# A change to a kernel

A Trainium2 kernel in raw Bass. Each change is traced through the code before it is run; then its result is given, and at the end why.

## The kernel

This version passes the check below. Parts that the changes do not touch are left out, as marked.

~~~python
from contextlib import ExitStack
import concourse.bass as bass
from concourse import mybir
ALU = mybir.AluOpType
ACT = mybir.ActivationFunctionType
AX = mybir.AxisListType
F32 = mybir.dt.float32
BF16 = mybir.dt.bfloat16
I32 = mybir.dt.int32
P = 128
B, T, D = 32, 256, 256
NT = T // P
KD = D // P
LATENT = 64
def linear_attention(nc, res, ident, x_in, wthT, wphT, wgT, prefetch):
    L2 = 2 * LATENT
    with ExitStack() as ctx:
        def sb(name, shape, dt=F32):
            return ctx.enter_context(nc.sbuf_tensor("A_" + name, shape, dt))
        def psum(name, shape):
            return ctx.enter_context(nc.psum_tensor("A_" + name, shape, F32))
        def sem(name):
            return ctx.enter_context(nc.semaphore("A_" + name))
# ... lines 24 to 26 left out
        xT = sb("xT", [P, KD, T])
# ... lines 28 to 37 left out
        weights, x_loaded, xn_ready, xT_done, xT_ready, tp_done, tp_ready = map(
            sem, "weights x_loaded xn_ready xT_done xT_ready tp_done tp_ready".split())
        tT_done, tT_ready, u_done, u_ready, v_done, v_ready, out_done, out_added = map(
# ... lines 41 to 54 left out
        def _(pool):
            def copy_x(b, i):
                if i is not None:
                    pool.wait_ge(u_done, b - 1)
                nc.gpsimd.tensor_copy(xn[:, b % 2 if i is None else i], res[:, b]).then_inc(xn_ready, 1)
# ... lines 60 to 129 left out
        def _(act):
            def copy_x(b):
                act.wait_ge(xT_done, b + 1)
                nc.scalar.activation(xT[:], ps_xT[:], ACT.Copy).then_inc(xT_ready, 1)
            def copy_theta(b):
                act.wait_ge(tT_done, b + 1)
                act.wait_ge(out_done, b)
                nc.scalar.activation(thetaT[:], ps_tT[0:LATENT], ACT.Copy).then_inc(tT_ready, 1)
            def copy_u(b):
                act.wait_ge(u_done, b + 1)
                nc.scalar.activation(u[:], ps_u[:], ACT.Copy).then_inc(u_ready, 1)
            def copy_v(b):
                act.wait_ge(v_done, b + 1)
                nc.scalar.activation(v[:], ps_v[:], ACT.Copy, scale=D ** -0.5).then_inc(v_ready, 1)
# ... lines 144 to 153 left out
        def _(dve):
# ... lines 155 to 157 left out
            def add_out(b):
                dve.wait_ge(out_done, b + 1)
                nc.vector.tensor_tensor(res[:, b], res[:, b], ps_out[:], ALU.add).then_inc(out_added, 1)
            copy_tp(0, 0)
            copy_tp(1, 1)
            add_out(0)
            copy_tp(2, 0)
            with dve.Fori(1, B // 2 - 1) as j:
                for i in range(2):
                    add_out(j * 2 + (i - 1))
                    copy_tp(j * 2 + (i + 1), 1 - i)
            add_out(B - 3)
            copy_tp(B - 1, 1)
# ... lines 171 to 181 stand in the diff
    sp.dma_start(w["bo"][:], i["L0_xattn_bo"].rearrange("(a n) -> a n", a=1).partition_broadcast(P)).then_inc(w_loaded, 16)
def cross_attention(nc, res, ident, half, eps, ctxT, ctx_loaded, w, w_loaded):
# ... lines 184 to 226 stand in the diff
        @block.gpsimd
        def _(pool):
            def norm_scale(b):
                pool.wait_ge(aggr, b + 1)
                nc.gpsimd.tensor_tensor(veps[:], mv[:, :, 1], eps[:], ALU.add).then_inc(var_eps, 1)
                pool.wait_ge(var_eps, b + 1)
                nc.gpsimd.tensor_tensor(rstd[:], veps[:], half[:], ALU.pow).then_inc(rstd_ready, 1)
            def keep_residual(b):
                pool.wait_ge(xn_ready, b + 1)
# ... lines 236 to 444 stand in the diff
                for t in range(NT):
                    last = nc.vector.bn_stats(st[:, t], res[:, b, t])
                last.then_inc(stats, 1)
                dve.wait_ge(stats, b + 1)
                dve.sem_inc(stats_seen)
                for t in range(NT):
                    last = nc.vector.bn_aggr(mv[:, t], st[:, t])
                last.then_inc(aggr, 1)
            def norm_apply(b):
                dve.wait_ge(rstd_ready, b + 1)
                dve.wait_ge(xT_done, b)
                dve.wait_ge(resid_ready, b)
                for t in range(NT):
# ... lines 458 to 515 stand in the diff
    NB = NTOK // T
    with ExitStack() as ctx:
        def sb(name, shape, dt=F32):
            return ctx.enter_context(nc.sbuf_tensor("C_" + name, shape, dt))
        def psum(name, shape):
            return ctx.enter_context(nc.psum_tensor("C_" + name, shape, F32))
# ... lines 522 to 538 left out
        xT = sb("xT", [P, KD, NTOK])
# ... lines 540 to 545 left out
        def sem(name):
            return ctx.enter_context(nc.semaphore("C_" + name))
        in_loaded, gu_loaded0, gu_loaded1, dn_loaded0, dn_loaded1, step, stats, aggr, var_eps, rstd_ready, xn_ready = map(
            sem, "in_loaded gu_loaded0 gu_loaded1 dn_loaded0 dn_loaded1 step stats aggr var_eps rstd_ready xn_ready".split())
        xT_done, xT_ready, coef_ready, cT_done, cT_ready, bias_done, acc_init = map(
            sem, "xT_done xT_ready coef_ready cT_done cT_ready bias_done acc_init".split())
        h_done, h_read, sig_ready, inter_step, inter_ready, d_done, d_read = map(
            sem, "h_done h_read sig_ready inter_step inter_ready d_done d_read".split())
# ... lines 554 to 727 left out
def retention_weights(nc, ctx):
    shapes = {"wqk": [P, KD, 2 * D], "wvg": [P, KD, 2 * D], "wgt": [P, KD, RET_H], "wo": [P, KD, D], "upto": [P, P],
# ... lines 730 to 737 left out
def gated_retention(nc, res, ident, half, eps, w, w_loaded, prefetch):
    H, HD, U = RET_H, RET_D, RET_U
    HT = H // 2
    with ExitStack() as ctx:
        def sb(name, shape, dt=F32):
            return ctx.enter_context(nc.sbuf_tensor("D_" + name, shape, dt))
        def psum(name, shape):
            return ctx.enter_context(nc.psum_tensor("D_" + name, shape, F32))
        wqk, wvg, wgt, wo, upto, after, head_mask, block_mask, sel, nsel = (w[k] for k in (
# ... lines 747 to 763 left out
        xT = sb("xT", [P, KD, T])
# ... lines 765 to 783 left out
        kT = sb("kT", [P, NT, 2, P])
# ... lines 785 to 790 left out
        oT = sb("oT", [P, 2, T])
# ... lines 792 to 801 left out
        ps_s = psum("ps_s", [P, 2, 512])
# ... lines 803 to 808 left out
        set_ready, stats, seen, aggr, var_eps, rstd_ready, xn_ready, resid_ready = map(
            sem, "set_ready stats seen aggr var_eps rstd_ready xn_ready resid_ready".split())
        xT_done, qk_done, vg_done, z_done, bc_done, bcT_done, qkT_done, qdT_done = map(
            sem, "xT_done qk_done vg_done z_done bc_done bcT_done qkT_done qdT_done".split())
        e_done, s_done, st_done, av_done, o_done, yT_done, w_done = map(
            sem, "e_done s_done st_done av_done o_done yT_done w_done".split())
        xT_ready, qk_raw, vg_raw, ssq_ready, ze_ready, zl_ready, dec_ready, qkT_ready, qdT_ready = map(
            sem, "xT_ready qk_raw vg_raw ssq_ready ze_ready zl_ready dec_ready qkT_ready qdT_ready".split())
        exp_ready, oT_ready, osq_ready, o_ready, eg_ready, yT_ready, norm_step = map(
            sem, "exp_ready oT_ready osq_ready o_ready eg_ready yT_ready norm_step".split())
        z_step, z_ready, ld_ready, f_step, f_ready, qk_ready, v_ready, att_raw, state_ready, oss_ready = map(
            sem, "z_step z_ready ld_ready f_step f_ready qk_ready v_ready att_raw state_ready oss_ready".split())
        y_step, y_ready, sg_step, sg_ready, res_ready = map(sem, "y_step y_ready sg_step sg_ready res_ready".split())
# ... lines 822 to 855 left out
            def keep_residual(b):
                pool.wait_ge(xn_ready, b + 1)
                nc.gpsimd.tensor_copy(res[:, b], xn[:]).then_inc(resid_ready, 1)
# ... lines 859 to 1101 left out
            def exponential(b, n):
                act.wait_ge(e_done, b * U + n + 1)
                nc.scalar.activation(dexp[:, n % 2], ps_e[:].rearrange("p a n -> p (a n)"), ACT.Exp).then_inc(exp_ready, 1)
            def copy_x(b):
                act.wait_ge(xT_done, b + 1)
                nc.scalar.activation(xT[:].rearrange("p k t -> p (k t)"), ps_f[0][:], ACT.Copy).then_inc(xT_ready, 1)
# ... lines 1108 to 1138 left out
            def copy_oT(b):
                act.wait_ge(av_done, b * U + U)
                nc.scalar.activation(oT[:], ps_oT[:], ACT.Copy).then_inc(oT_ready, 1)
# ... lines 1142 to 1288 left out
            def add_out(b):
                dve.wait_ge(resid_ready, b + 1)
                dve.wait_ge(w_done, b + 1)
                nc.vector.tensor_tensor(res[:, b], res[:, b], ps_f[0][:].rearrange("p (t d) -> p t d", t=NT), ALU.add)\
                    .then_inc(res_ready, 1)
# ... lines 1294 to 1341 left out
    shapes = {"bq": [P, KD], "bk": [P, KD], "wqT": [P, KD, D], "wk": [P, D], "wv": [P, D], "bv": [S, D]}
# ... lines 1343 to 1351 left out
    S = w["bv"].shape[0]
    sp.dma_start(w["bv"][:], i["L1_xattn_bv"].rearrange("(a n) -> a n", a=1).partition_broadcast(S)).then_inc(w_loaded, 16)
def cross_attention_and_tokens(nc, res, ident, ctxT, w, w_loaded, logits, gammaT, betaT, gateT, x5_d, out):
    S = ctxT.shape[2]
# ... lines 1356 to 1359 left out
        def sb(name, shape, dt=F32):
            return ctx.enter_context(nc.sbuf_tensor("E_" + name, shape, dt))
        def psum(name, shape):
            return ctx.enter_context(nc.psum_tensor("E_" + name, shape, F32))
        def sem(name):
            return ctx.enter_context(nc.semaphore("E_" + name))
        wqT, wk, wv, bq, bk, bv = (w[k] for k in ("wqT", "wk", "wv", "bq", "bk", "bv"))
# ... lines 1367 to 1380 left out
        xT = sb("xT", [P, KD, T])
        ctx_cur = sb("ctx_cur", [P, S])
        kT = sb("kT", [P, KD, S])
# ... lines 1384 to 1386 left out
        prob = sb("prob", [P, NT, S])
        rsum = sb("rsum", [P, NT])
        rinv = sb("rinv", [P, NT])
        pT = sb("pT", [S, NT, P])
# ... lines 1391 to 1397 left out
        ps_s = psum("ps_s", [P, 512])
        ps_p = psum("ps_p", [P, 512])
# ... lines 1400 to 1403 left out
        set_ready, bias_ready, stats, seen, aggr, var_eps, rstd_ready, xn_ready, resid_ready, ctx_ready = map(
            sem, "set_ready bias_ready stats seen aggr var_eps rstd_ready xn_ready resid_ready ctx_ready".split())
        xT_done, k_done, kq_done, v_done, s_done, pT_done, o_done, nT_done, l_done = map(
            sem, "xT_done k_done kq_done v_done s_done pT_done o_done nT_done l_done".split())
        xT_ready, k_ready, kq_ready, v_ready, max_ready, exp_ready, pT_ready, inv_ready, res_ready = map(
            sem, "xT_ready k_ready kq_ready v_ready max_ready exp_ready pT_ready inv_ready res_ready".split())
# ... lines 1410 to 1433 left out
            def stage_context(b):
                pool.wait_ge(v_done, b)
                nc.gpsimd.tensor_copy(ctx_cur[:], ctxT[:, b]).then_inc(ctx_ready, 1)
            def norm_scale(n, lo, hi):
                pool.wait_ge(aggr, n + 1)
                nc.gpsimd.tensor_tensor(veps[:, lo:hi], mv[:, lo:hi, :, 1], eps[:, lo:hi], ALU.add).then_inc(var_eps, 1)
                pool.wait_ge(var_eps, n + 1)
                nc.gpsimd.tensor_tensor(rstd[:, lo:hi], veps[:, lo:hi], half[:, lo:hi], ALU.pow).then_inc(rstd_ready, 1)
# ... lines 1442 to 1453 left out
            def keep_residual(b):
                pool.wait_ge(xn_ready, b + 1)
                nc.gpsimd.tensor_copy(res[:, b], xn[:]).then_inc(resid_ready, 1)
# ... lines 1457 to 1484 left out
            def project_k(b):
                pe.wait_ge(ctx_ready, b + 1)
                for m in range(KD):
                    last = nc.tensor.matmul(k_out[:, m], wk[:, m * P:(m + 1) * P], ctx_cur[:], start=True, stop=True)
                last.then_inc(k_done, 1)
# ... lines 1490 to 1495 left out
            def project_v(b):
                pe.wait_ge(v_ready, b)
                nc.tensor.matmul(ps_v[0:S, 0:D], ctx_cur[:], wv[:], start=True, stop=True).then_inc(v_done, 1)
# ... lines 1499 to 1507 left out
            def transpose_probs(b):
                pe.wait_ge(exp_ready, b * NT + NT)
                for t in range(NT):
                    last = nc.tensor.transpose(ps_p[0:S, t * P:(t + 1) * P], prob[:, t], ident[:])
                last.then_inc(pT_done, 1)
# ... lines 1513 to 1560 left out
            def copy_x(b):
                act.wait_ge(xT_done, b + 1)
                nc.scalar.activation(xT[:], ps_x[:], ACT.Copy).then_inc(xT_ready, 1)
            def copy_k(b):
                act.wait_ge(k_done, b + 1)
                for m in range(KD):
                    last = nc.scalar.activation(kT[:, m], k_out[:, m], ACT.Identity, bias=bk[:, m:m + 1])
                last.then_inc(k_ready, 1)
# ... lines 1569 to 1571 left out
            def exponential(b):
                act.wait_ge(max_ready, b + 1)
                for t in range(NT):
                    nc.scalar.activation(prob[:, t], s_out[:, t], ACT.Exp, bias=nmx[:, t:t + 1],
                                         accum_out=rsum[:, t:t + 1]).then_inc(exp_ready, 1)
            def copy_pT(b):
                act.wait_ge(pT_done, b + 1)
                nc.scalar.activation(pT[:].rearrange("s t i -> s (t i)"), ps_p[0:S, 0:NT * P], ACT.Copy).then_inc(pT_ready, 1)
# ... lines 1580 to 1628 left out
            def copy_v(b):
                dve.wait_ge(v_done, b + 1)
                nc.vector.tensor_tensor(v[:], ps_v[0:S, 0:D], bv[:], ALU.add).then_inc(v_ready, 1)
# ... lines 1632 to 1689 left out
def route(nc, ones, logits, before, table, capacity, xg, prefetch):
# ... lines 1691 to 1694 left out
    with ExitStack() as ctx:
        def sb(name, shape, dt=F32):
            return ctx.enter_context(nc.sbuf_tensor("G_" + name, shape, dt))
# ... lines 1698 to 1705 left out
        first = sb("first", [P, NTILE])
# ... lines 1707 to 1710 left out
        prob = sb("prob", [P, NTILE])
# ... lines 1712 to 1723 left out
        head = sb("head", [P, 2, NTILE], BF16)
# ... lines 1725 to 1752 left out
        def _(pe):
# ... lines 1754 to 1756 left out
            def place(i, u, first=False, last=False):
                pe.wait_ge(match_ready, i + 1)
                for c in range(TI):
                    mm = nc.tensor.matmul(ps_place[:, c, 0:PARTS * E], match[:, u, c * P:(c + 1) * P], content[:, i],
# ... lines 1761 to 1837 left out
def moe_ffn(nc, ident, half, gammaT, betaT, table, x5_d, xg, wi, wo, w_in, wi_d, wo_d, out, capacity):
    E, _, I = wi_d.shape
# ... lines 1840 to 1842 left out
    rows = out.rearrange("b t d -> (b t) d")
    with ExitStack() as ctx:
        def sb(name, shape, dt=F32):
            return ctx.enter_context(nc.sbuf_tensor("H_" + name, shape, dt))
        def psum(name, shape):
            return ctx.enter_context(nc.psum_tensor("H_" + name, shape, F32))
        def sem(name):
# ... lines 1850 to 1865 left out
        stats, seen, aggr, var_eps, rstd_ready, ng_ready, xT_done, tok_ready, h_done, h_ready, d_done, sum_ready, fin_ready = map(
# ... lines 1867 to 1876 left out
        def _(pool):
            def norm_scale(n, eps):
# ... lines 1879 to 1987 left out
        def _(dve):
# ... lines 1989 to 2005 left out
            def after(e, u, n, first):
                for t in range(TI):
                    dve.wait_ge(d_done, e * TI + 2 * (t // 2) + 2)
                    nc.vector.scalar_tensor_tensor(xg[:, u, t], ps_d[t // 2][:, t % 2], slots[:, u, t, 1:2].bitcast(F32), xg[:, u, t],
                                                   ALU.mult, ALU.add).then_inc(sum_ready, 1)
                dve.wait_ge(sum_ready, e * TI + TI)
# ... lines 2012 to 2033 left out
def program(nc, i, out):
    with ExitStack() as ctx:
        res = ctx.enter_context(nc.sbuf_tensor("res", [P, B, NT, D], F32))
        ident = ctx.enter_context(nc.sbuf_tensor("ident", [P, P], F32))
        ones = ctx.enter_context(nc.sbuf_tensor("ones", [P, P], F32))
        half = ctx.enter_context(nc.sbuf_tensor("half", [P, NT], F32))
        eps = ctx.enter_context(nc.sbuf_tensor("eps", [P, NT], F32))
        ctxT = ctx.enter_context(nc.sbuf_tensor("ctxT", [P, B, i["ctxT"].shape[2]], F32))
        set_ready = ctx.enter_context(nc.semaphore("set_ready"))
        ctx_loaded = ctx.enter_context(nc.semaphore("ctx_loaded"))
        with nc.Block() as block:
            @block.gpsimd
            def _(pool):
                nc.gpsimd.memset(half[:], -0.5)
                nc.gpsimd.memset(eps[:], 1e-5)
                nc.gpsimd.memset(ones[:], 1.0).then_inc(set_ready, 1)
                pool.wait_ge(set_ready, 1)
# ... lines 2051 to 2057 stand in the diff
            linear_attention(nc, res, ident, i["x"], i["L0_attn_W_thetaT"], i["L0_attn_W_phiT"], i["L0_attn_W_gT"], prefetch_cross)
            cross_attention(nc, res, ident, half, eps, ctxT, ctx_loaded, w, w_loaded)
        NTOK, E = B * T, i["L1_ffn_wi"].shape[0]
        before = ctx.enter_context(nc.sbuf_tensor("before", [P, P], F32))
        gateT = ctx.enter_context(nc.sbuf_tensor("gateT", [P, KD, E], F32))
        gammaT = ctx.enter_context(nc.sbuf_tensor("gammaT", [P, KD], F32))
        betaT = ctx.enter_context(nc.sbuf_tensor("betaT", [P, KD], F32))
        table = ctx.enter_context(nc.sbuf_tensor("table", [P, E * CAPACITY // P, 2], I32))
        logits = ctx.enter_context(nc.sbuf_tensor("logits", [P, NTOK // P, E], F32))
        with ExitStack() as single:
# ... lines 2068 to 2077 left out
            with ExitStack() as retention:
                w, w_loaded = retention_weights(nc, retention)
# ... lines 2080 to 2087 left out
        I = wi_d.shape[2]
        xg = ctx.enter_context(nc.sbuf_tensor("xg", [P, 2, CAPACITY // P, D], F32))
        wi = ctx.enter_context(nc.sbuf_tensor("wi", [P, 2, KD, I], F32))
        wo = ctx.enter_context(nc.sbuf_tensor("wo", [P, 2, I // P, D], F32))
        w_in = [ctx.enter_context(nc.semaphore(f"w_in{u}")) for u in range(2)]
        def prefetch_experts(sp):
            for e in range(2):
                load_experts(sp, wi, wo, w_in, wi_d, wo_d, e, e)
        route(nc, ones, logits, before, table, CAPACITY, xg, prefetch_experts)
        moe_ffn(nc, ident, half, gammaT, betaT, table, x5_d, xg, wi, wo, w_in, wi_d, wo_d, out, CAPACITY)
CAPACITY = 512
def kernel(**inputs):
    import ml_dtypes
    import numpy as np
    import concourse.bacc as bacc
# ... lines 2103 to 2110 stand in the diff
        arrays[k] = given[k]
    w, bias = given["L0_ffn_gate_up_proj"], given["L0_ffn_gate_up_proj_bias"]
    arrays["L0_ffn_gate_up"] = np.concatenate([w[..., ::2], w[..., 1::2]], -1)
    arrays["L0_ffn_gate_up_bias"] = np.concatenate([bias[:, ::2], bias[:, 1::2]], -1).reshape(len(bias), -1, P).transpose(2, 0, 1)
    for k in ("L1_xattn_bq", "L1_xattn_Wk", "L1_xattn_bk", "L1_xattn_Wv", "L1_xattn_bv", "L1_ffn_ln_gamma", "L1_ffn_ln_beta",
              "L1_ffn_wi", "L1_ffn_wo"):
        arrays[k] = given[k]
    arrays["L1_xattn_WqT"], arrays["L1_ffn_gateT"] = given["L1_xattn_Wq"].T, given["L1_ffn_gate_weight"].T
    arrays["L1_attn_wqk"] = np.concatenate([given["L1_attn_Wq"], given["L1_attn_Wk"]], 1)
# ... lines 2120 to 2122 left out
    row, col = np.arange(P)[:, None], np.arange(P)[None, :]
# ... lines 2124 to 2132 left out
    arrays = {k: np.ascontiguousarray(a) for k, a in arrays.items()}
# ... lines 2134 to 2138 left out
~~~

## The check

Each version is built for the chip and then run in the instruction-level simulator with its race detector on. The run must end, and the outputs must be finite and agree with the reference within bounds. A version can fail by a data race, a semaphore race, a deadlock, NaN or inf, wrong values, a read of memory that it has not written, or a refusal by the build. The simulator fills memory that was never written with NaN and refuses most reads of bytes that still belong to an earlier tile. The race detector takes semaphore waits and drains, with what follows from them, as order. Queue order serves between TensorE's matmuls and transposes, except in the row-tile case below; on another engine it does not order a compute instruction's write after an earlier compute instruction's read, whatever the distance. It also counts as data races, when nothing orders them, two engines on one PSUM bank and 32-partition quadrant, reads included; two matmuls from different row tiles of one tiling mode into one bank and quadrant; and two Pool instructions in which different Q7 cores both read or both write the same 16 partitions, the cores being counted from each operand's start partition. A wait on an engine's compute instruction covers its earlier compute instructions. Most reads of SBUF or PSUM bytes last written under another tensor's name are refused, padding included.

## Change 1, to the kernel above

~~~diff
--- before.py
+++ after.py
@@ -171,11 +171,11 @@
             add_out(B - 2)
             add_out(B - 1)
 def cross_attention_weights(nc, ctx, inner):
-    shapes = {"wq": [P, KD, inner], "wk": [P, inner], "wv": [P, inner], "wo": [P, inner // P, D], "bo": [P, D]}
+    shapes = {"wqT": [P, inner // P, D], "wk": [P, inner], "wv": [P, inner], "wo": [P, inner // P, D], "bo": [P, D]}
     w = {k: ctx.enter_context(nc.sbuf_tensor("B_" + k, shape, F32)) for k, shape in shapes.items()}
     return w, ctx.enter_context(nc.semaphore("B_w_loaded"))
 def load_cross_attention_weights(sp, w, w_loaded, i):
-    sp.dma_start(w["wq"][:], i["L0_xattn_Wq"].rearrange("(k p) n -> p k n", p=P)).then_inc(w_loaded, 16)
+    sp.dma_start(w["wqT"][:], i["L0_xattn_WqT"].rearrange("(m p) n -> p m n", p=P)).then_inc(w_loaded, 16)
     sp.dma_start(w["wk"][:], i["L0_xattn_Wk"]).then_inc(w_loaded, 16)
     sp.dma_start(w["wv"][:], i["L0_xattn_Wv"]).then_inc(w_loaded, 16)
     sp.dma_start(w["wo"][:], i["L0_xattn_Wo"].rearrange("(k p) n -> p k n", p=P)).then_inc(w_loaded, 16)
@@ -184,43 +184,47 @@
     H, HD, S = 16, 64, ctxT.shape[2]
     INNER = H * HD
     MT = INNER // P
-    HU = 8
-    HB = 4
-    UNITS = [(g, t) for g in range(H // HU) for t in range(NT)]
-    U = len(UNITS)
+    Q = 4
+    HQ = H // Q
+    KB = 3
+    G = 32
+    U = T // (2 * G)
+    GROUPS = [range(0, 3), range(3, 6), range(6, 8)]
+    STEPS = [(k, g) for k in range(KD) for g in range(3)]
+    NA = len(STEPS)
     with ExitStack() as ctx:
         def sb(name, shape, dt=F32):
             return ctx.enter_context(nc.sbuf_tensor("B_" + name, shape, dt))
         def psum(name, shape):
             return ctx.enter_context(nc.psum_tensor("B_" + name, shape, F32))
-        wq, wk, wv, wo, bo = (w[k] for k in ("wq", "wk", "wv", "wo", "bo"))
+        wqT, wk, wv, wo, bo = (w[k] for k in ("wqT", "wk", "wv", "wo", "bo"))
         st = sb("st", [P, NT, 6])
         mv = sb("mv", [P, NT, 2])
         veps = sb("veps", [P, NT])
         rstd = sb("rstd", [P, NT])
         xn = sb("xn", [P, NT, D])
-        xT = sb("xT", [P, KD, T])
-        ctx_cur = sb("ctx_cur", [P, S])
-        qT = sb("qT", [P, MT, T])
-        kT = sb("kT", [P, MT, S])
-        v = sb("v", [S, INNER])
-        mx = sb("mx", [P, 2, HU])
-        prob = sb("prob", [P, 2, HU * S])
-        rsum = sb("rsum", [P, U, HU])
-        rinv = sb("rinv", [P, U, HU])
-        pT = sb("pT", [S, 2, HU, P])
+        xT = sb("xT", [P, 2, KD, T])
+        ctx_k = sb("ctx_k", [P, 2, S])
+        ctx_v = sb("ctx_v", [P, KB * G])
+        kT = sb("kT", [P, MT, 2, S])
+        xk = sb("xk", [P, 2, KD, H, S])
+        v = sb("v", [P, 2, KB, HQ, HD])
+        mx = sb("mx", [P, 2, 2 * HQ])
+        prob = sb("prob", [P, 2, 2, HQ, KB * G])
+        rsum = sb("rsum", [P, U, 2 * HQ])
+        rinv = sb("rinv", [P, U, 2 * HQ])
+        pT = sb("pT", [P, KB, HQ, T])
         oT = sb("oT", [P, MT, T])
         ps_s = [psum(f"ps_s{i}", [P, 2, 512]) for i in range(2)]
-        ps_p = [psum(f"ps_p{i}", [P, 512]) for i in range(2)]
-        ps_m = [psum(f"ps_m{i}", [P, 512]) for i in range(2)]
+        ps_m = psum("ps_m", [P, 4, 512])
         def sem(name):
             return ctx.enter_context(nc.semaphore("B_" + name))
-        stats, stats_seen, aggr, var_eps, rstd_ready, xn_ready, resid_ready, ctx_ready = map(
-            sem, "stats stats_seen aggr var_eps rstd_ready xn_ready resid_ready ctx_ready".split())
-        s_done, pT_done, av_done, q_done, k_done, v_done, xT_done, w_done = map(
-            sem, "s_done pT_done av_done q_done k_done v_done xT_done w_done".split())
-        exp_ready, pT_ready, oT_ready, q_ready, k_ready, v_ready, xT_ready = map(
-            sem, "exp_ready pT_ready oT_ready q_ready k_ready v_ready xT_ready".split())
+        stats, stats_seen, aggr, var_eps, rstd_ready, xn_ready, resid_ready, ctxk_ready, ctxv_ready, pads_ready = map(
+            sem, "stats stats_seen aggr var_eps rstd_ready xn_ready resid_ready ctxk_ready ctxv_ready pads_ready".split())
+        s_done, av_done, xk_done, k_done, v_done, xT_done, w_done = map(
+            sem, "s_done av_done xk_done k_done v_done xT_done w_done".split())
+        exp_ready, pT_ready, oT_ready, xk_ready, k_ready, v_ready, xT_ready = map(
+            sem, "exp_ready pT_ready oT_ready xk_ready k_ready v_ready xT_ready".split())
         max_ready, sub_ready, sum_ready, inv_ready, prob_ready, res_ready = map(
             sem, "max_ready sub_ready sum_ready inv_ready prob_ready res_ready".split())
         block = ctx.enter_context(nc.Block())
@@ -236,209 +240,259 @@
                 for t in range(NT):
                     last = nc.gpsimd.tensor_tensor(res[:, b, t], xn[:, t], bo[:], ALU.add)
                 last.then_inc(resid_ready, 1)
-            def stage_context(b):
-                pool.wait_ge(v_done, b * 2)
-                nc.gpsimd.tensor_copy(ctx_cur[:], ctxT[:, b]).then_inc(ctx_ready, 1)
+            def stage_keys(j, b, first=False):
+                if not first:
+                    pool.wait_ge(k_done, j * 3)
+                nc.gpsimd.tensor_copy(ctx_k[:], ctxT[:, b:b + 2] if first else ctxT[:, bass.ds(b, 2)]).then_inc(ctxk_ready, 1)
+            def stage_values(b, first=False):
+                if not first:
+                    pool.wait_ge(v_done, b * 2)
+                nc.gpsimd.tensor_copy(ctx_v[:, 0:S], ctxT[:, b]).then_inc(ctxv_ready, 1)
+            def batch(b, first=False):
+                stage_values(b, first)
+                norm_scale(b)
+                keep_residual(b)
+            nc.gpsimd.memset(ctx_v[:], 0.0).then_inc(pads_ready, 1)
+            nc.gpsimd.memset(prob[:], 0.0).then_inc(pads_ready, 1)
             pool.wait_ge(w_loaded, 80)
             pool.wait_ge(ctx_loaded, 16)
-            with pool.Fori(0, B) as b:
-                stage_context(b)
-                norm_scale(b)
-                keep_residual(b)
+            pool.wait_ge(pads_ready, 2)
+            stage_keys(0, 0, first=True)
+            batch(0, first=True)
+            with pool.Fori(0, B // 2 - 1) as j:
+                stage_keys(j + 1, j * 2 + 2)
+                batch(j * 2 + 1)
+                batch(j * 2 + 2)
+            batch(B - 1)
         @block.tensor
         def _(pe):
-            def scores(b, n):
-                g, t = UNITS[n]
-                for h in range(HU):
-                    r = h % 2 * HD
-                    m = g * HU // 2 + h // 2
-                    last = nc.tensor.matmul(ps_s[n % 2][:, h % 2, h // 2 * S:(h // 2 + 1) * S],
-                                            qT[r:r + HD, m, t * P:(t + 1) * P], kT[r:r + HD, m],
-                                            start=True, stop=True)
-                last.then_inc(s_done, 1)
-            def transpose_probs(b, n):
-                pe.wait_ge(prob_ready, b * U + n + 1)
-                for h in range(HU):
-                    if h % HB == 0 and n % 2:
-                        pe.wait_ge(pT_ready, b * 2 * U + 2 * n + h // HB - 1)
-                    last = nc.tensor.transpose(ps_p[h // HB][0:S, h % HB * P:(h % HB + 1) * P],
-                                               prob[:, n % 2, h * S:(h + 1) * S], ident[:])
-                    if h % HB == HB - 1:
-                        last.then_inc(pT_done, 1)
-            def values(b, n, bank):
-                pe.wait_ge(pT_ready, b * 2 * U + 2 * n + 2)
-                for h in range(HU):
-                    head = UNITS[n][0] * HU + h
-                    r = h % 2 * HD
-                    last = nc.tensor.matmul(ps_m[bank][r:r + HD, h // 2 * P:(h // 2 + 1) * P], v[:, head * HD:(head + 1) * HD],
-                                            pT[:, n % 2, h % 2 * HB + h // 2], start=True, stop=True)
-                last.then_inc(av_done, 1)
             def transpose_x(b, bank):
                 pe.wait_ge(xn_ready, b + 1)
                 for k in range(KD):
                     for t in range(NT):
-                        last = nc.tensor.transpose(ps_m[bank][:, k * T + t * P:k * T + (t + 1) * P],
+                        last = nc.tensor.transpose(ps_m[:, bank, k * T + t * P:k * T + (t + 1) * P],
                                                    xn[:, t, k * P:(k + 1) * P], ident[:])
                 last.then_inc(xT_done, 1)
-            def project_q(b, c, bank):
-                for m in range(2):
+            def project_k(g, bank):
+                for i, m in enumerate(GROUPS[g]):
+                    last = nc.tensor.matmul(ps_m[:, bank, i * 2 * S:(i + 1) * 2 * S], wk[:, m * P:(m + 1) * P],
+                                            ctx_k[:].rearrange("p b s -> p (b s)"), start=True, stop=True)
+                last.then_inc(k_done, 1)
+            def fold_keys(n, banks):
+                k, g = STEPS[n]
+                for i, m in enumerate(GROUPS[g]):
+                    for c in range(2):
+                        rows = slice(c * HD, (c + 1) * HD)
+                        last = nc.tensor.matmul(ps_m[:, banks[c], i * 2 * S:(i + 1) * 2 * S], wqT[rows, m, k * P:(k + 1) * P],
+                                                kT[rows, m].rearrange("p b s -> p (b s)"), start=True, stop=True)
+                last.then_inc(xk_done, 1)
+            def project_v(kb, bank, col, last):
+                for q in range(Q):
+                    mm = nc.tensor.matmul(ps_m[q * G:(q + 1) * G, bank, col:col + HQ * HD], ctx_v[:, kb * G:(kb + 1) * G],
+                                          wv[:].rearrange("p (r q n) -> p q r n", r=2, q=Q)[:, q], start=True, stop=True)
+                if last:
+                    mm.then_inc(v_done, 1)
+            def project_values(b, bank0, bank1, free0, free1):
+                pe.wait_ge(ctxv_ready, b + 1)
+                free0()
+                project_v(0, bank0, 0, False)
+                project_v(1, bank0, HQ * HD, True)
+                free1()
+                project_v(2, bank1, 0, True)
+            def scores(u, par):
+                for g in range(2):
                     for k in range(KD):
-                        last = nc.tensor.matmul(ps_m[bank][:, m * T:(m + 1) * T], wq[:, k, (2 * c + m) * P:(2 * c + m + 1) * P],
-                                                xT[:, k], start=k == 0, stop=k == KD - 1)
-                last.then_inc(q_done, 1)
-            def project_k(b, c, bank):
-                for m in range(HB):
-                    last = nc.tensor.matmul(ps_m[bank][:, m * S:(m + 1) * S], wk[:, (HB * c + m) * P:(HB * c + m + 1) * P],
-                                            ctx_cur[:], start=True, stop=True)
-                last.then_inc(k_done, 1)
-            def project_v(b, c, bank):
-                nc.tensor.matmul(ps_m[bank][0:S], ctx_cur[:], wv[:, c * 512:(c + 1) * 512],
-                                 start=True, stop=True).then_inc(v_done, 1)
+                        for q in range(Q):
+                            last = nc.tensor.matmul(
+                                ps_s[u % 2][q * G:(q + 1) * G, g, 0:HQ * S], xT[:, par, k, (2 * u + g) * G:(2 * u + g + 1) * G],
+                                xk[:, par, k].rearrange("p (r q c) s -> p q r (c s)", r=2, q=Q)[:, q],
+                                start=k == 0, stop=k == KD - 1)
+                last.then_inc(s_done, 1)
+            def values(b, par):
+                pe.wait_ge(pT_ready, b * U + U)
+                pe.wait_ge(v_ready, b * 2 + 2)
+                for r in range(2):
+                    for kb in range(KB):
+                        for q in range(Q):
+                            rows = slice(q * G, (q + 1) * G)
+                            for c in range(2):
+                                last = nc.tensor.matmul(ps_m[c * HD:(c + 1) * HD, q, r * T:(r + 1) * T], v[rows, par, kb, 2 * r + c],
+                                                        pT[rows, kb, 2 * r + c], start=kb == 0, stop=kb == KB - 1)
+                last.then_inc(av_done, 1)
             def project_out(b, t, bank):
+                pe.wait_ge(oT_ready, b * 2 + 2)
                 for m in range(MT):
-                    last = nc.tensor.matmul(ps_m[bank][:, 0:D], oT[:, m, t * P:(t + 1) * P], wo[:, m],
+                    last = nc.tensor.matmul(ps_m[:, bank, 0:D], oT[:, m, t * P:(t + 1) * P], wo[:, m],
                                             start=m == 0, stop=m == MT - 1)
                 last.then_inc(w_done, 1)
-            def body(b, more):
+            def nothing():
+                pass
+            def even(b, j, prev, more):
                 nb = b + 1
-                transpose_probs(b, 0)
                 pe.wait_ge(sub_ready, b * U + 1)
-                scores(b, 2)
-                transpose_probs(b, 1)
+                scores(2, 0)
+                if prev:
+                    project_out(b - 1, 0, 0)
                 pe.wait_ge(sub_ready, b * U + 2)
-                scores(b, 3)
-                pe.wait_ge(res_ready, b * 2)
+                scores(3, 0)
+                if prev:
+                    project_out(b - 1, 1, 1)
+                transpose_x(nb, 2)
                 if more:
-                    pe.wait_ge(ctx_ready, nb + 1)
-                    project_k(nb, 0, 0)
-                    project_k(nb, 1, 1)
-                    pe.wait_ge(k_ready, b * 2 + 3)
-                values(b, 0, 0)
+                    pe.wait_ge(ctxk_ready, j + 2)
+                    project_k(0, 3)
+                project_values(nb, 0, 1, (lambda: pe.wait_ge(res_ready, b * 2 - 1)) if prev else nothing,
+                               (lambda: pe.wait_ge(res_ready, b * 2)) if prev else nothing)
+                pe.wait_ge(xT_ready, nb + 1)
                 if more:
-                    pe.wait_ge(k_ready, b * 2 + 4)
-                    transpose_x(nb, 1)
-                pe.wait_ge(oT_ready, b * U + 1)
-                values(b, 1, 0)
-                transpose_probs(b, 2)
+                    project_k(1, 2)
+                    pe.wait_ge(k_ready, j * 3 + 4)
+                    project_k(2, 3)
+                pe.wait_ge(sub_ready, b * U + 3)
+                scores(0, 1)
+                pe.wait_ge(sub_ready, b * U + 4)
+                scores(1, 1)
+                pe.wait_ge(v_ready, nb * 2 + 2)
                 if more:
-                    pe.wait_ge(xT_ready, b + 2)
-                    project_q(nb, 0, 1)
-                transpose_probs(b, 3)
-                pe.wait_ge(oT_ready, b * U + 2)
+                    pe.wait_ge(k_ready, j * 3 + 6)
+                values(b, 0)
+            def odd(b, j, more):
+                nb = b + 1
+                pe.wait_ge(sub_ready, b * U + 1)
+                scores(2, 1)
+                project_out(b - 1, 0, 0)
+                pe.wait_ge(sub_ready, b * U + 2)
+                scores(3, 1)
                 if more:
-                    project_q(nb, 1, 0)
-                    pe.wait_ge(q_ready, b * U + 5)
-                values(b, 2, 1)
+                    fold_keys(0, (2, 3))
+                project_out(b - 1, 1, 1)
                 if more:
-                    pe.wait_ge(q_ready, b * U + 6)
-                    project_q(nb, 2, 0)
-                pe.wait_ge(oT_ready, b * U + 3)
-                values(b, 3, 1)
-                if more:
-                    pe.wait_ge(q_ready, b * U + 7)
-                    project_q(nb, 3, 0)
-                pe.wait_ge(oT_ready, b * U + 4)
-                if more:
-                    project_v(nb, 0, 1)
-                    pe.wait_ge(q_ready, b * U + 8)
-                    project_v(nb, 1, 0)
+                    pe.wait_ge(xk_ready, j * NA + 7)
+                    fold_keys(1, (2, 3))
+                    pe.wait_ge(res_ready, b * 2 - 1)
+                    transpose_x(nb, 0)
+                    pe.wait_ge(xk_ready, j * NA + 8)
+                    fold_keys(2, (2, 3))
+                    project_values(nb, 1, 0, lambda: pe.wait_ge(res_ready, b * 2), lambda: pe.wait_ge(xT_ready, nb + 1))
+                    pe.wait_ge(xk_ready, j * NA + 9)
+                    fold_keys(3, (2, 3))
+                    pe.wait_ge(v_ready, nb * 2 + 2)
+                    fold_keys(4, (0, 1))
+                    pe.wait_ge(xk_ready, j * NA + 10)
+                    fold_keys(5, (2, 3))
                     pe.wait_ge(sub_ready, b * U + 3)
-                    scores(nb, 0)
-                    pe.wait_ge(v_ready, b * 2 + 3)
-                project_out(b, 0, 1)
-                if more:
+                    pe.wait_ge(xk_ready, j * NA + 12)
+                    scores(0, 0)
                     pe.wait_ge(sub_ready, b * U + 4)
-                    scores(nb, 1)
-                    pe.wait_ge(v_ready, b * 2 + 4)
-                project_out(b, 1, 0)
+                    scores(1, 0)
+                else:
+                    pe.wait_ge(res_ready, b * 2)
+                values(b, 1)
             pe.wait_ge(w_loaded, 80)
-            pe.wait_ge(ctx_ready, 1)
-            project_k(0, 0, 0)
-            project_k(0, 1, 1)
-            pe.wait_ge(k_ready, 2)
-            transpose_x(0, 1)
+            pe.wait_ge(ctxk_ready, 1)
+            for g in range(3):
+                project_k(g, g)
+            transpose_x(0, 3)
+            pe.wait_ge(k_ready, 3)
             pe.wait_ge(xT_ready, 1)
-            project_q(0, 0, 0)
-            project_q(0, 1, 1)
-            pe.wait_ge(q_ready, 2)
-            project_q(0, 2, 0)
-            project_q(0, 3, 1)
-            pe.wait_ge(q_ready, 4)
-            project_v(0, 0, 0)
-            project_v(0, 1, 1)
+            for n in range(NA):
+                if n >= 2:
+                    pe.wait_ge(xk_ready, n - 1)
+                fold_keys(n, (n % 2 * 2, n % 2 * 2 + 1))
+            project_values(0, 0, 1, lambda: pe.wait_ge(xk_ready, NA - 1), nothing)
+            pe.wait_ge(xk_ready, NA)
             scores(0, 0)
-            scores(0, 1)
+            scores(1, 0)
             pe.wait_ge(v_ready, 2)
-            with pe.Fori(0, B - 1) as b:
-                body(b, True)
-            body(B - 1, False)
+            even(0, 0, False, True)
+            odd(1, 0, True)
+            with pe.Fori(1, B // 2 - 1) as j:
+                even(j * 2, j, True, True)
+                odd(j * 2 + 1, j, True)
+            even(B - 2, B // 2 - 1, True, False)
+            odd(B - 1, B // 2 - 1, False)
+            project_out(B - 1, 0, 0)
+            project_out(B - 1, 1, 1)
         @block.scalar
         def _(act):
-            def copy_pT(b, n):
-                for i in range(2):
-                    act.wait_ge(pT_done, b * 2 * U + 2 * n + i + 1)
-                    nc.scalar.activation(pT[:, n % 2, i * HB:(i + 1) * HB], ps_p[i][0:S], ACT.Copy).then_inc(pT_ready, 1)
-            def exponential(b, n):
-                act.wait_ge(sub_ready, b * U + n + 1)
-                nc.scalar.activation(prob[:, n % 2], prob[:, n % 2], ACT.Exp, scale=HD ** -0.5).then_inc(exp_ready, 1)
-            def copy_k(b, c, bank):
-                act.wait_ge(k_done, b * 2 + c + 1)
-                nc.scalar.activation(kT[:, c * HB:(c + 1) * HB], ps_m[bank][:, 0:HB * S], ACT.Copy).then_inc(k_ready, 1)
-            def copy_x(b, bank):
+            def exponential(b, u):
+                p = prob[:, u % 2].rearrange("p g h k -> p (g h) k")[:, :, 0:S]
+                act.wait_ge(sub_ready, b * U + u + 1)
+                nc.scalar.activation(p, p, ACT.Exp, scale=HD ** -0.5).then_inc(exp_ready, 1)
+            def copy_k(j, g, bank):
+                ms = GROUPS[g]
+                act.wait_ge(k_done, j * 3 + (g + 1))
+                nc.scalar.activation(kT[:, ms[0]:ms[-1] + 1].rearrange("p m b s -> p (m b s)"), ps_m[:, bank, 0:len(ms) * 2 * S],
+                                     ACT.Copy).then_inc(k_ready, 1)
+            def copy_folded(j, n, banks):
+                k, g = STEPS[n]
+                ms = GROUPS[g]
+                act.wait_ge(xk_done, j * NA + (n + 1))
+                for c in range(2):
+                    last = nc.scalar.activation(xk[:, :, k].rearrange("p b (m c) s -> p c m b s", c=2)[:, c, ms[0]:ms[-1] + 1],
+                                                ps_m[:, banks[c], 0:len(ms) * 2 * S].rearrange("p (m b s) -> p m b s", b=2, s=S),
+                                                ACT.Copy)
+                last.then_inc(xk_ready, 1)
+            def copy_x(b, par, bank):
                 act.wait_ge(xT_done, b + 1)
-                nc.scalar.activation(xT[:], ps_m[bank][:], ACT.Copy).then_inc(xT_ready, 1)
-            def copy_q(b, c, bank):
-                act.wait_ge(q_done, b * 4 + c + 1)
-                nc.scalar.activation(qT[:, 2 * c:2 * c + 2], ps_m[bank][:], ACT.Copy).then_inc(q_ready, 1)
-            def copy_v(b, c, bank):
-                act.wait_ge(v_done, b * 2 + c + 1)
-                nc.scalar.activation(v[:, c * 512:(c + 1) * 512], ps_m[bank][0:S], ACT.Copy).then_inc(v_ready, 1)
-            def copy_oT(b, n, bank):
-                g, t = UNITS[n]
-                act.wait_ge(av_done, b * U + n + 1)
-                nc.scalar.activation(oT[:, g * 4:(g + 1) * 4, t * P:(t + 1) * P],
-                                     ps_m[bank][:].rearrange("p (c i) -> p c i", c=4), ACT.Copy).then_inc(oT_ready, 1)
-            def body(b, more):
+                nc.scalar.activation(xT[:, par].rearrange("p k t -> p (k t)"), ps_m[:, bank], ACT.Copy).then_inc(xT_ready, 1)
+            def copy_v(b, par, bank0, bank1):
+                act.wait_ge(v_done, b * 2 + 1)
+                nc.scalar.activation(v[:, par, 0:2].rearrange("p a h d -> p (a h d)"), ps_m[:, bank0], ACT.Copy).then_inc(v_ready, 1)
+                act.wait_ge(v_done, b * 2 + 2)
+                nc.scalar.activation(v[:, par, 2].rearrange("p h d -> p (h d)"), ps_m[:, bank1, 0:HQ * HD], ACT.Copy)\
+                    .then_inc(v_ready, 1)
+            def copy_oT(b):
+                act.wait_ge(av_done, b + 1)
+                for r in range(2):
+                    nc.scalar.activation(oT[:, 4 * r:4 * r + 4], ps_m[:, :, r * T:(r + 1) * T], ACT.Copy).then_inc(oT_ready, 1)
+            def even(b, j, prev, more):
                 nb = b + 1
-                copy_pT(b, 0)
-                copy_pT(b, 1)
+                if prev:
+                    copy_oT(b - 1)
+                exponential(b, 1)
+                exponential(b, 2)
+                exponential(b, 3)
+                copy_x(nb, 1, 2)
+                if more:
+                    copy_k(j + 1, 0, 3)
+                copy_v(nb, 1, 0, 1)
+                if more:
+                    copy_k(j + 1, 1, 2)
+                    copy_k(j + 1, 2, 3)
+                exponential(nb, 0)
+            def odd(b, j, more):
+                nb = b + 1
+                copy_oT(b - 1)
+                exponential(b, 1)
                 exponential(b, 2)
                 if more:
-                    copy_k(nb, 0, 0)
-                    copy_k(nb, 1, 1)
+                    copy_folded(j + 1, 0, (2, 3))
                 exponential(b, 3)
-                copy_oT(b, 0, 0)
                 if more:
-                    copy_x(nb, 1)
-                copy_oT(b, 1, 0)
-                copy_pT(b, 2)
-                if more:
-                    copy_q(nb, 0, 1)
-                copy_pT(b, 3)
-                if more:
-                    copy_q(nb, 1, 0)
-                copy_oT(b, 2, 1)
-                if more:
-                    copy_q(nb, 2, 0)
-                copy_oT(b, 3, 1)
-                if more:
-                    copy_q(nb, 3, 0)
-                    copy_v(nb, 0, 1)
-                    copy_v(nb, 1, 0)
+                    copy_folded(j + 1, 1, (2, 3))
+                    copy_x(nb, 0, 0)
+                    copy_folded(j + 1, 2, (2, 3))
+                    copy_v(nb, 0, 1, 0)
+                    copy_folded(j + 1, 3, (2, 3))
+                    copy_folded(j + 1, 4, (0, 1))
+                    copy_folded(j + 1, 5, (2, 3))
                     exponential(nb, 0)
-                    exponential(nb, 1)
-            copy_k(0, 0, 0)
-            copy_k(0, 1, 1)
-            copy_x(0, 1)
-            for c in range(4):
-                copy_q(0, c, c % 2)
-            copy_v(0, 0, 0)
-            copy_v(0, 1, 1)
+            for g in range(3):
+                copy_k(0, g, g)
+            copy_x(0, 0, 3)
+            for n in range(NA):
+                copy_folded(0, n, (n % 2 * 2, n % 2 * 2 + 1))
+            copy_v(0, 0, 0, 1)
             exponential(0, 0)
-            exponential(0, 1)
-            with act.Fori(0, B - 1) as b:
-                body(b, True)
-            body(B - 1, False)
+            even(0, 0, False, True)
+            odd(1, 0, True)
+            with act.Fori(1, B // 2 - 1) as j:
+                even(j * 2, j, True, True)
+                odd(j * 2 + 1, j, True)
+            even(B - 2, B // 2 - 1, True, False)
+            odd(B - 1, B // 2 - 1, False)
+            copy_oT(B - 1)
         @block.vector
         def _(dve):
             def norm_stats(b):
@@ -458,58 +512,63 @@
                     last = nc.vector.tensor_scalar(xn[:, t], res[:, b, t], mv[:, t, 0:1], rstd[:, t:t + 1],
                                                    ALU.subtract, ALU.mult)
                 last.then_inc(xn_ready, 1)
-            def shift(b, n):
-                sc = ps_s[n % 2][:, :, 0:HB * S].rearrange("p a (h k) -> p a h k", k=S)
-                m = mx[:, n % 2]
-                dve.wait_ge(s_done, b * U + n + 1)
-                nc.vector.tensor_reduce(m.rearrange("p (a h) -> p a h", a=2), sc, AX.X, ALU.max).then_inc(max_ready, 1)
-                dve.wait_ge(max_ready, b * U + n + 1)
-                nc.vector.tensor_tensor(prob[:, n % 2].rearrange("p (a h k) -> p a h k", a=2, k=S), sc,
-                                        m.rearrange("p (a h) -> p a h", a=2).unsqueeze(3).to_broadcast([P, 2, HB, S]),
+            def shift(b, u):
+                sc = ps_s[u % 2][:, :, 0:HQ * S].rearrange("p g (h k) -> p g h k", k=S)
+                m = mx[:, u % 2].rearrange("p (g h) -> p g h", g=2)
+                dve.wait_ge(s_done, b * U + u + 1)
+                nc.vector.tensor_reduce(m, sc, AX.X, ALU.max).then_inc(max_ready, 1)
+                dve.wait_ge(max_ready, b * U + u + 1)
+                nc.vector.tensor_tensor(prob[:, u % 2, :, :, 0:S], sc, m.unsqueeze(3).to_broadcast([P, 2, HQ, S]),
                                         ALU.subtract).then_inc(sub_ready, 1)
-            def normalise(b, n):
-                p = prob[:, n % 2].rearrange("p (h k) -> p h k", k=S)
-                dve.wait_ge(exp_ready, b * U + n + 1)
-                nc.vector.tensor_reduce(rsum[:, n], p, AX.X, ALU.add).then_inc(sum_ready, 1)
-                dve.wait_ge(sum_ready, b * U + n + 1)
-                nc.vector.reciprocal(rinv[:, n], rsum[:, n]).then_inc(inv_ready, 1)
-                dve.wait_ge(inv_ready, b * U + n + 1)
-                nc.vector.tensor_tensor(p, p, rinv[:, n].unsqueeze(2).to_broadcast([P, HU, S]), ALU.mult).then_inc(prob_ready, 1)
-            def add_out(b, t, bank):
+            def normalise(b, u, first=False):
+                p = prob[:, u % 2].rearrange("p g h k -> p (g h) k")[:, :, 0:S]
+                dve.wait_ge(exp_ready, b * U + u + 1)
+                nc.vector.tensor_reduce(rsum[:, u], p, AX.X, ALU.add).then_inc(sum_ready, 1)
+                dve.wait_ge(sum_ready, b * U + u + 1)
+                nc.vector.reciprocal(rinv[:, u], rsum[:, u]).then_inc(inv_ready, 1)
+                dve.wait_ge(inv_ready, b * U + u + 1)
+                nc.vector.tensor_tensor(p, p, rinv[:, u].unsqueeze(2).to_broadcast([P, 2 * HQ, S]), ALU.mult).then_inc(prob_ready, 1)
+                dve.wait_ge(prob_ready, b * U + u + 1)
+                if not first:
+                    dve.wait_ge(av_done, b)
+                for g in range(2):
+                    tok = slice((2 * u + g) * G, (2 * u + g + 1) * G)
+                    last = nc.vector.transpose(pT[:, :, :, tok].rearrange("p a h j -> p h a j"),
+                                               prob[:, u % 2, g].rearrange("p h (a j) -> p h a j", j=G))
+                last.then_inc(pT_ready, 1)
+            def add_out(b, t):
                 dve.wait_ge(w_done, b * 2 + t + 1)
-                nc.vector.tensor_tensor(res[:, b, t], res[:, b, t], ps_m[bank][:, 0:D], ALU.add).then_inc(res_ready, 1)
-            def body(b, more):
+                nc.vector.tensor_tensor(res[:, b, t], res[:, b, t], ps_m[:, t, 0:D], ALU.add).then_inc(res_ready, 1)
+            def body(b, first=False, more=True):
                 nb = b + 1
-                dve.wait_ge(pT_done, b * 2 * U + 2)
+                normalise(b, 0, first)
+                normalise(b, 1, first)
                 shift(b, 2)
                 if more:
                     norm_stats(nb)
-                dve.wait_ge(pT_done, b * 2 * U + 4)
                 shift(b, 3)
                 if more:
                     norm_apply(nb)
-                normalise(b, 2)
-                normalise(b, 3)
+                normalise(b, 2, first)
+                if not first:
+                    dve.wait_ge(resid_ready, b)
+                    add_out(b - 1, 0)
+                    add_out(b - 1, 1)
+                normalise(b, 3, first)
                 if more:
-                    dve.wait_ge(pT_done, b * 2 * U + 6)
                     shift(nb, 0)
-                    normalise(nb, 0)
-                dve.wait_ge(resid_ready, b + 1)
-                add_out(b, 0, 1)
-                if more:
-                    dve.wait_ge(pT_done, b * 2 * U + 8)
                     shift(nb, 1)
-                    normalise(nb, 1)
-                add_out(b, 1, 0)
+            dve.wait_ge(pads_ready, 2)
             norm_stats(0)
             norm_apply(0)
             shift(0, 0)
             shift(0, 1)
-            normalise(0, 0)
-            normalise(0, 1)
-            with dve.Fori(0, B - 1) as b:
-                body(b, True)
-            body(B - 1, False)
+            body(0, first=True)
+            with dve.Fori(1, B - 1) as b:
+                body(b)
+            body(B - 1, more=False)
+            for t in range(NT):
+                add_out(B - 1, t)
 def expert_ffn(nc, res, ident, half, idx_d, rw_d, wgu_d, bgu_d, wdn_d, bdn_d, prefetch):
     E, NTOK = wgu_d.shape[0], idx_d.shape[0]
     TI = NTOK // P
@@ -2051,7 +2110,7 @@
                 nc.gpsimd.affine_select(out=ident[:], in_=ones[:], compare_op=ALU.is_equal, fill=0.0, base=0,
                                         pattern=[[-1, P]], channel_multiplier=1)
         with ExitStack() as cross:
-            w, w_loaded = cross_attention_weights(nc, cross, i["L0_xattn_Wq"].shape[1])
+            w, w_loaded = cross_attention_weights(nc, cross, i["L0_xattn_Wk"].shape[1])
             def prefetch_cross(sp):
                 sp.dma_start(ctxT[:], i["ctxT"].rearrange("b p s -> p b s")).then_inc(ctx_loaded, 16)
                 load_cross_attention_weights(sp, w, w_loaded, i)
@@ -2103,8 +2162,9 @@
     from concourse.bass_utils import run_bass_kernel_spmd
     nc = bacc.Bacc("TRN2", target_bir_lowering=False, num_devices=1)
     given = {k: np.asarray(v) for k, v in inputs.items()}
-    arrays = {k: given[k] for k in ("x", "L0_xattn_Wq", "L0_xattn_Wk", "L0_xattn_Wv", "L0_xattn_Wo", "L0_xattn_bo")}
+    arrays = {k: given[k] for k in ("x", "L0_xattn_Wk", "L0_xattn_Wv", "L0_xattn_Wo", "L0_xattn_bo")}
     arrays["ctxT"] = given["ctx_512"].transpose(0, 2, 1)
+    arrays["L0_xattn_WqT"] = given["L0_xattn_Wq"].T
     for k in ("L0_attn_W_theta", "L0_attn_W_phi", "L0_attn_W_g"):
         arrays[k + "T"] = given[k].T
     for k in ("L0_ffn_router_indices", "L0_ffn_routing_weights", "L0_ffn_down_proj", "L0_ffn_down_proj_bias"):
~~~

### Trace

1. Hunks in order.
 - Weights: `wq` becomes `wqT` [128, 8, 256], loaded from `L0_xattn_WqT`; there are still five loads of 16.
 - Setup: four head groups `Q`, 32-token groups, and per-parity `xT`, `xk`, `v`. `prob` and `ctx_v` are padded to 96 keys. `ps_m` is one 4-bank tensor, and the semaphores are renamed.
 - Pool: `stage_keys` per pair, `stage_values` per batch, two pad memsets.
 - TensorE: keys folded through `wqT`, tiled scores and values, `even`/`odd` bodies.
 - ScalarE: matching copies.
 - VectorE: `shift`, `normalise` with 32x32 transposes, `add_out` delayed by one batch.
 - Host: the transposed array and the shape taken from Wk.

2. PSUM and shapes. `ps_s` takes 2 x 2 banks and `ps_m` 4, together 8. S is not printed. `project_k` needs 3·2·S ≤ 512, and the padding needs S ≤ 96. S = 77 would give 462 and 308 columns, but S cannot be settled here. `xk` is the large SBUF tensor, 2·2·16·S·4 bytes (19712 at S = 77). With `res` at 65536 the sum stays far below 208 KiB.

3. Head order. `wv` is split "(r q n)" with n = 128, so head = 8r + 2q + c. `scores` reads `xk` as "(r q c)", local index 2r + c, and `values` reads `v[rows, par, kb, 2 * r + c]`. Its output sits in bank q, columns rT, partitions 64c, and `copy_oT` places it in `oT[:, 4r + q]`. That is head//2, so the mapping holds. The transpose turns partition 32q+i, free (h, a, j) into partition 32q+j, free (a, h, i), which is `pT[rows, kb, h, tok]`.

4. Could row tiles share a bank? In `fold_keys`, half c writes `banks[c]`. In `values`, row tile q writes bank q. Neither mixes row tiles within a bank. In `scores` and `project_v` the tiles are column tiles, each in its own quadrant. The Trainium skill's PSUM page says different column tiles may share a bank. In `values`, the r = 1 start clears the bits of a bank whose r = 0 group is already complete, so the r = 0 data stays.

5. Are the pads written before use? Pool memsets all of `prob` and `ctx_v`, and VectorE waits `pads_ready` 2 before its first write. `ctx_v` columns S..95 stay zero, so the pad rows of `v` are zero. All 128 partitions of `v` come from four 32-row outputs. Closed.

6. Prologue banks. Keys go to 0, 1, 2 and x to 3. `k_ready` 3 and `xT_ready` 1 free all four. Fold n ≥ 2 waits `xk_ready` n-1, which is the copy of fold n-2. `project_values(0, 0, 1)` waits `xk_ready` 5, which is the copy of fold 4 out of banks 0 and 1. `xk_ready` 6 precedes the first scores.

7. `even(0)`: x(1) to bank 2, keys to bank 3, values to 0 and 1 after `v_ready` 2. Then `xT_ready` 2 frees bank 2 and `k_ready` 4 frees bank 3. `v_ready` 4 and `k_ready` 6 free everything before `values(0, 0)`. For b = 2, `oT_ready` 4 frees all four banks, `project_out(1, t, t)` uses banks 0 and 1, and `res_ready` 3 and 4 free them.

8. `odd(1)`, j = 0: folds 0 to 3 on (2, 3) wait `xk_ready` 7, 8, 9 in turn. x(2) goes to bank 0 after `res_ready` 1. Values go to bank 1 after `res_ready` 2, then to bank 0 after `xT_ready` 3. Fold 4 on (0, 1) waits `v_ready` 6. Fold 5 waits `xk_ready` 10, and scores wait 12. `copy_folded` overwrites both parities of `xk` only after `xk_done`, which follows `scores(3, 1)` on TensorE. Closed.

9. Is there a cycle? In `even(b)`, `project_values(nb)` waits on `add_out(b-1)`. That comes after `normalise(b, 2)` and `norm_apply(nb)`. Those need Pool's `batch(nb)`, which waits `v_done` 2·nb from the previous batch. `stage_keys(j+1)` waits `k_done` 3(j+1), already reached. ScalarE runs `copy_oT(b-1)` before exponentials 1 to 3. No cycle appears.

10. VectorE WAR. `shift(b, 2)` rewrites `prob[0]` after the transposes of `normalise(b, 0)`. The intervening `dve.wait_ge(max_ready, ...)` covers earlier VectorE instructions. `mx`, `rsum` and `mv` are covered by similar self-waits. `pT` is rewritten after `av_done` ≥ b.

11. Next, `res`. Pool's `keep_residual(b)` writes `res[:, b, t]` and increments `resid_ready` once. VectorE's `add_out(b, t)` reads and writes the same bytes. The removed body held `dve.wait_ge(resid_ready, b + 1)` before `add_out(b, ...)`. The new body holds `dve.wait_ge(resid_ready, b)` before `add_out(b - 1, ...)`. At b = 1 that is value 1 for batch 0, and at b = 31 it is value 31 for batch 30. Both are right.

12. Batch 31 is added by the tail `for t in range(NT): add_out(B - 1, t)`. Is `resid_ready` 32 awaited anywhere? The tail has no wait, and `add_out` itself waits only `w_done` 63 and 64. `norm_apply(b)` waits `resid_ready` b, at most 31 for b = 31, and there is no `norm_apply(32)`.

13. Could `w_done` carry the order indirectly? It comes from `project_out(31)`, then `oT_ready` 64, `av_done` 32, and `pT_ready` and `v_ready`. On Pool's side these reach `ctxv_ready` 32 and `rstd_ready` 32, both issued before `keep_residual(31)`. That instruction waits `xn_ready` 32 and is Pool's last; only `resid_ready` leaves it. TensorE and ScalarE never wait on `resid_ready`. So Pool's write of `res[:, 31]` and VectorE's read and write of it have no order between them. In practice Pool would likely finish long before, so the values could come out right, but the detector counts ordering rather than time.

14. Forecast: the banks, counts and layout of the new body trace clean. The deciding fault is the tail `add_out(B - 1, t)`, which runs without `resid_ready` 32. It is present on every schedule, as an SBUF race between Pool and VectorE on `res[:, 31]`. A build refusal of the multi-dimensional VectorE transpose is the lesser risk, since the Trainium skill does not give its pattern limits. A data race is expected.

Verdict before the run: it fails with a data race (chance of passing: 4 in 100).

### Result

The version failed with a data race.

~~~text
RaceCondition: Single-core race (core 0)
READ(res) without proper synchronization with prior op WRITE(res) which is Pool instruction #219, but this READ is only synchronized with Pool instructions through #218.
Prior Instruction I-544 :  PL TensorTensor wait:S[B_xn_ready]>=32 out=[dt.float32@res_set+15872:[[16384, 128], [1, 256]]] in=[dt.float32@B_xn_set:[[512, 128], [1, 256]], dt.float32@B_bo_set:[[256, 128], [1, 256]]] op=AluOpType.add 
Current Instruction I-2232 : DVE TensorTensor wait:S[B_w_done]>=63 out=[dt.float32@res_set+15872:[[16384, 128], [1, 256]]] in=[dt.float32@res_set+15872:[[16384, 128], [1, 256]], dt.float32@B_ps_m_set:[[2048, 128], [1, 256]]] op=AluOpType.add  update:S[B_res_ready]++1
~~~

## Trying a fix

Steps 11 to 14 found it: Pool #219 is the first `tensor_tensor` of `keep_residual(31)`, writing `res[:, 31, 0]`, and the DVE read waiting `B_w_done` 63 is the tail's `add_out(B - 1, 0)`. The tail must wait `resid_ready` 32, which also covers t = 1.

~~~diff
--- before.py
+++ after.py
@@ -568,4 +568,5 @@
                 body(b)
             body(B - 1, more=False)
+            dve.wait_ge(resid_ready, B)
             for t in range(NT):
                 add_out(B - 1, t)
~~~

`keep_residual` increments `resid_ready` once per batch on its last instruction, so the count ends at B = 32 and covers both writes of batch 31. Pool's last step needs only `xn_ready` 32, long issued by VectorE, so the wait adds no cycle and no space. The remaining risk is a fault that this race hid: another unordered pair near the tail, or wrong values from the folded layout. Chance of passing: 87 in 100.

The patched version passed the check.

The patched version passed; it was not run on a chip. The run confirms that the one wait closes the reported race and that this race hid no second fault that the check finds. The patch cures the fault and keeps the whole change. It holds only the last batch's two additions until `keep_residual(31)` is done, order that they need. The waits in `body` already cover batches 0 to 30, so no other `add_out` needs mending.

## Why change 1 failed

The deciding rule is that a wait orders two engines only up to the count it names, and that an engine's write is covered for another engine only by a chain of waits or drains, with what follows from them, starting at or after that write. It comes from the check's description and from the Trainium skill's architecture page: engines run in parallel and are ordered only by semaphores. Before the change, `dve.wait_ge(resid_ready, b + 1)` stood in the same body as both additions, the last batch's included.

A chip has the same missing order, so wrong values are possible there; Pool would likely finish well earlier (not run).

The trace in hindsight. The forecast was right. Steps 11 to 13 decided it, and they hold.

Step 2 left S open because it is not printed, and step 14 left the limits of the VectorE transpose open. The patched version keeps those lines, so the check accepts both. Steps 4 to 10 found no fault in banks, counts or cycles, and the patched version passes with all of those lines unchanged.

To carry over. When a loop body is shifted so that it finishes the previous batch, check that every order which the body's waits gave also holds in the peeled tail, at the last count, by a wait there or by a chain of other waits. The wait inside the helper may not be enough.
